# # Rebalancing the prologue and the hand-over to the second layer: weight split shared with GpSimd, earlier fold matmuls, reordered tail on ScalarE, VectorE and TensorE

A Trainium2 kernel in raw Bass, reviewed for correctness before it was run.

## The reference

~~~python
import numpy as np
import jax
import jax.numpy as jnp
def _softmax(x, axis=-1):
    return jax.nn.softmax(x, axis=axis)
def _gelu(x):
    return jax.nn.gelu(x, approximate=True)
def _silu(x):
    return jax.nn.silu(x)
def _sigmoid(x):
    return jax.nn.sigmoid(x)
def _layernorm(x, axis=-1, eps=1e-05):
    m = jnp.mean(x, axis=axis, keepdims=True)
    v = jnp.var(x, axis=axis, keepdims=True)
    return (x - m) / jnp.sqrt(v + eps)
def _scatter_add(tgt, idx, src, axis=0):
    return tgt.at[idx].add(src)
def _segment_sum(src, seg, n):
    return jax.ops.segment_sum(src, seg, n)
kernel_name = 'mk_adaln_ffn_d2_seqx_r8_5d3135'
def setup_inputs(seed: int=0):
    np.random.seed(seed)
    _w = jnp.asarray
    def _rec_inputs():
        import jax
        import jax.numpy as jnp
        _rk = jax.random.key(seed)
        x = -0.000125 + 0.9999 * jax.random.normal(jax.random.fold_in(_rk, 1), (128, 32, 512), jnp.float32)
        _lenS = 32 - jax.random.randint(jax.random.fold_in(_rk, 7), (128,), 0, max(1, 32 // 4) + 1, jnp.int32)
        _lenS2 = 32 - jax.random.randint(jax.random.fold_in(_rk, 8), (128,), 0, max(1, 32 // 4) + 1, jnp.int32)
        cond_128 = 0.0061147 + 1.02565 * jax.random.normal(jax.random.fold_in(_rk, 11), (128, 128), jnp.float32)
        fside_S_0 = -0.022604 + 0.987366 * jax.random.normal(jax.random.fold_in(_rk, 12), (32,), jnp.float32)
        return (x, cond_128, fside_S_0)
    x, cond_128, fside_S_0 = _rec_inputs()
    def _L0_cond_setup():
        import jax, jax.numpy as jnp
        import numpy as np
        K = 8
        T = 1.0
        D_EMBD = 128
        IN_C = 32
        OUT_C = 32
        BS = 32
        H = 512
        HID = 128
        key = jax.random.key(seed)
        ks = jax.random.split(key, 10)
        s = lambda fan_in: 1.0 / np.sqrt(fan_in)
        return {'x': jax.random.normal(ks[0], (BS, IN_C, H), dtype=jnp.float32), 'embedding': jax.random.normal(ks[1], (BS, D_EMBD), dtype=jnp.float32), 'W0': jax.random.normal(ks[2], (D_EMBD, HID), dtype=jnp.float32) * s(D_EMBD), 'b0': jnp.zeros((HID,), dtype=jnp.float32), 'W1': jax.random.normal(ks[3], (HID, HID), dtype=jnp.float32) * s(HID), 'b1': jnp.zeros((HID,), dtype=jnp.float32), 'W2': jax.random.normal(ks[4], (HID, K), dtype=jnp.float32) * s(HID), 'b2': jnp.zeros((K,), dtype=jnp.float32), 'weight': jax.random.normal(ks[5], (K, OUT_C, IN_C, 1), dtype=jnp.float32) * s(IN_C), 'bias_k': jax.random.normal(ks[6], (K, OUT_C), dtype=jnp.float32) * 0.1}
    _L0_cond_all = _L0_cond_setup()
    _L0_cond_in = {k: v for k, v in _L0_cond_all.items() if k in ('W0', 'b0', 'W1', 'b1', 'W2', 'b2', 'weight', 'bias_k')}
    del _L0_cond_all
    def _L0_ffn_setup():
        import math
        import jax, jax.numpy as jnp
        import numpy as np
        SCALING = 16.0 / 32.0
        def real_fourier_orthogonal_multiply(c):
            n = c.shape[-1]
            sqrt_n = math.sqrt(n)
            pair_scale = math.sqrt(n / 2.0)
            max_f = (n - 1) // 2
            work = c.astype(jnp.float32)
            dc = (work[..., 0] * sqrt_n)[..., None].astype(jnp.complex64)
            cos = work[..., 1:1 + 2 * max_f:2] * pair_scale
            sin = work[..., 2:2 + 2 * max_f:2] * pair_scale
            mid = (cos - 1j * sin).astype(jnp.complex64)
            parts = [dc, mid]
            if n % 2 == 0:
                parts.append((work[..., -1] * sqrt_n)[..., None].astype(jnp.complex64))
            spectrum = jnp.concatenate(parts, axis=-1)
            return jnp.fft.irfft(spectrum, n=n, axis=-1).astype(c.dtype)
        key = jax.random.key(seed)
        ks = jax.random.split(key, 9)
        B, S, D_in, D_out, R0, R1, E = (4, 256, 512, 512, 32, 8, 3)
        x = jax.random.normal(ks[0], (B, S, D_in), dtype=jnp.float32)
        W_base = jax.random.normal(ks[1], (D_out, D_in), dtype=jnp.float32) * 0.02
        b_base = jax.random.normal(ks[2], (D_out,), dtype=jnp.float32) * 0.02
        enc0 = jax.random.normal(ks[3], (R0, D_in), dtype=jnp.float32) * 0.02
        enc1 = jax.random.normal(ks[4], (R1, D_in), dtype=jnp.float32) * 0.02
        coefs0 = jax.random.normal(ks[5], (E, D_out, R0), dtype=jnp.float32) * 0.02
        coefs1 = jax.random.normal(ks[6], (E, D_out, R1), dtype=jnp.float32) * 0.02
        mask0 = jax.random.randint(ks[7], (E, D_out, R0), 0, 2).astype(bool)
        mask1 = jax.random.randint(ks[8], (E, D_out, R1), 0, 2).astype(bool)
        return dict(x=x, W_base=W_base, b_base=b_base, enc0=enc0, enc1=enc1, coefs0=coefs0, coefs1=coefs1, mask0=mask0, mask1=mask1)
    _L0_ffn_all = _L0_ffn_setup()
    _L0_ffn_in = {k: v for k, v in _L0_ffn_all.items() if k in ('W_base', 'b_base', 'enc0', 'enc1', 'coefs0', 'coefs1', 'mask0', 'mask1')}
    del _L0_ffn_all
    def _L1_cond_setup():
        import jax, jax.numpy as jnp
        import numpy as np
        from jax import lax
        N, C_IN, L = (32, 32, 512)
        C_OUT, K, GROUPS = (32, 9, 4)
        C_DIM, PAD, STRIDE = (128, 4, 1)
        key = jax.random.key(seed)
        k1, k2, k3, k4, k5 = jax.random.split(key, 5)
        x = jax.random.normal(k1, (N, C_IN, L), dtype=jnp.float32)
        c = jax.random.normal(k2, (N, C_DIM), dtype=jnp.float32)
        weight = jax.random.normal(k3, (C_OUT, C_IN // GROUPS, K), dtype=jnp.float32)
        c_weight = jax.random.normal(k4, (C_OUT, C_DIM), dtype=jnp.float32)
        bias = jax.random.normal(k5, (C_OUT,), dtype=jnp.float32)
        return {'x': x, 'c': c, 'weight': weight, 'c_weight': c_weight, 'bias': bias}
    _L1_cond_all = _L1_cond_setup()
    _L1_cond_in = {k: v for k, v in _L1_cond_all.items() if k in ('weight', 'c_weight')}
    del _L1_cond_all
    def _L1_ffn_setup():
        import jax, jax.numpy as jnp
        import numpy as np
        EPS = 1e-05
        def weight_quant(w):
            s = jnp.clip(jnp.mean(jnp.abs(w)), EPS, None)
            wq = jnp.clip(jnp.round(w / s), -1.0, 1.0) * s
            return w + jax.lax.stop_gradient(wq - w)
        def act_quant(x):
            scale = 127.0 / jnp.clip(jnp.max(jnp.abs(x), axis=-1, keepdims=True), EPS, None)
            xq = jnp.clip(jnp.round(x * scale), -128.0, 127.0) / scale
            return x + jax.lax.stop_gradient(xq - x)
        def bitlinear(x, w):
            return act_quant(x) @ weight_quant(w).T
        key = jax.random.key(seed)
        k0, k1, k2, k3 = jax.random.split(key, 4)
        dim, hidden = (512, 1376)
        B, S = (2, 256)
        x = jax.random.normal(k0, (B, S, dim), dtype=jnp.float32)
        w1 = jax.random.normal(k1, (hidden, dim), dtype=jnp.float32) * 0.02
        w2 = jax.random.normal(k2, (dim, hidden), dtype=jnp.float32) * 0.02
        w3 = jax.random.normal(k3, (hidden, dim), dtype=jnp.float32) * 0.02
        return {'x': x, 'w1': w1, 'w2': w2, 'w3': w3}
    _L1_ffn_all = _L1_ffn_setup()
    _L1_ffn_in = {k: v for k, v in _L1_ffn_all.items() if k in ('w1', 'w2', 'w3')}
    del _L1_ffn_all
    return {'x': x, 'cond_128': cond_128, 'fside_S_0': fside_S_0, 'L0_cond_W0': _L0_cond_in['W0'], 'L0_cond_b0': _L0_cond_in['b0'], 'L0_cond_W1': _L0_cond_in['W1'], 'L0_cond_b1': _L0_cond_in['b1'], 'L0_cond_W2': _L0_cond_in['W2'], 'L0_cond_b2': _L0_cond_in['b2'], 'L0_cond_weight': _L0_cond_in['weight'], 'L0_cond_bias_k': _L0_cond_in['bias_k'], 'L0_ffn_W_base': _L0_ffn_in['W_base'], 'L0_ffn_b_base': _L0_ffn_in['b_base'], 'L0_ffn_enc0': _L0_ffn_in['enc0'], 'L0_ffn_enc1': _L0_ffn_in['enc1'], 'L0_ffn_coefs0': _L0_ffn_in['coefs0'], 'L0_ffn_coefs1': _L0_ffn_in['coefs1'], 'L0_ffn_mask0': _L0_ffn_in['mask0'], 'L0_ffn_mask1': _L0_ffn_in['mask1'], 'L1_cond_weight': _L1_cond_in['weight'], 'L1_cond_c_weight': _L1_cond_in['c_weight'], 'L1_ffn_w1': _L1_ffn_in['w1'], 'L1_ffn_w2': _L1_ffn_in['w2'], 'L1_ffn_w3': _L1_ffn_in['w3']}
def reference(x, cond_128, fside_S_0, L0_cond_W0, L0_cond_b0, L0_cond_W1, L0_cond_b1, L0_cond_W2, L0_cond_b2, L0_cond_weight, L0_cond_bias_k, L0_ffn_W_base, L0_ffn_b_base, L0_ffn_enc0, L0_ffn_enc1, L0_ffn_coefs0, L0_ffn_coefs1, L0_ffn_mask0, L0_ffn_mask1, L1_cond_weight, L1_cond_c_weight, L1_ffn_w1, L1_ffn_w2, L1_ffn_w3):
    import jax
    import jax.numpy as jnp
    def _L0_cond_ref(x, embedding, W0, b0, W1, b1, W2, b2, weight, bias_k):
        import jax, jax.numpy as jnp
        import numpy as np
        K = 8
        T = 1.0
        D_EMBD = 128
        IN_C = 32
        OUT_C = 32
        BS = 32
        H = 512
        HID = 128
        h = jax.nn.gelu(embedding @ W0 + b0, approximate=False)
        h = jax.nn.gelu(h @ W1 + b1, approximate=False)
        att = jax.nn.softmax((h @ W2 + b2) / T, axis=-1)
        agg_w = jnp.einsum('bk,koi->boi', att, weight[..., 0])
        agg_b = att @ bias_k
        out = jnp.einsum('boi,bih->boh', agg_w, x) + agg_b[:, :, None]
        return out
    def _L0_ffn_ref(x, W_base, b_base, enc0, enc1, coefs0, coefs1, mask0, mask1):
        import math
        import jax, jax.numpy as jnp
        import numpy as np
        SCALING = 16.0 / 32.0
        def real_fourier_orthogonal_multiply(c):
            n = c.shape[-1]
            sqrt_n = math.sqrt(n)
            pair_scale = math.sqrt(n / 2.0)
            max_f = (n - 1) // 2
            work = c.astype(jnp.float32)
            dc = (work[..., 0] * sqrt_n)[..., None].astype(jnp.complex64)
            cos = work[..., 1:1 + 2 * max_f:2] * pair_scale
            sin = work[..., 2:2 + 2 * max_f:2] * pair_scale
            mid = (cos - 1j * sin).astype(jnp.complex64)
            parts = [dc, mid]
            if n % 2 == 0:
                parts.append((work[..., -1] * sqrt_n)[..., None].astype(jnp.complex64))
            spectrum = jnp.concatenate(parts, axis=-1)
            return jnp.fft.irfft(spectrum, n=n, axis=-1).astype(c.dtype)
        base = jnp.einsum('bsd,od->bso', x, W_base) + b_base
        e0 = jnp.einsum('bsd,rd->bsr', x, enc0)
        e1 = jnp.einsum('bsd,rd->bsr', x, enc1)
        w0 = coefs0 * mask0.astype(coefs0.dtype)
        w1 = coefs1 * mask1.astype(coefs1.dtype)
        decoded = jnp.einsum('bsr,eor->ebso', e0, w0) + jnp.einsum('bsr,eor->ebso', e1, w1)
        transformed = real_fourier_orthogonal_multiply(decoded)
        update = transformed.sum(axis=0)
        return base + update * SCALING
    def _L1_cond_ref(x, c, weight, c_weight, bias):
        import jax, jax.numpy as jnp
        import numpy as np
        from jax import lax
        N, C_IN, L = (32, 32, 512)
        C_OUT, K, GROUPS = (32, 9, 4)
        C_DIM, PAD, STRIDE = (128, 4, 1)
        out = lax.conv_general_dilated(x, weight, window_strides=(STRIDE,), padding=[(PAD, PAD)], dimension_numbers=('NCH', 'OIH', 'NCH'), feature_group_count=GROUPS)
        ctx = jnp.einsum('nd,od->no', c, c_weight)
        out = out + ctx[:, :, None] + bias[None, :, None]
        return out
    def _L1_ffn_ref(x, w1, w2, w3):
        import jax, jax.numpy as jnp
        import numpy as np
        EPS = 1e-05
        def weight_quant(w):
            s = jnp.clip(jnp.mean(jnp.abs(w)), EPS, None)
            wq = jnp.clip(jnp.round(w / s), -1.0, 1.0) * s
            return w + jax.lax.stop_gradient(wq - w)
        def act_quant(x):
            scale = 127.0 / jnp.clip(jnp.max(jnp.abs(x), axis=-1, keepdims=True), EPS, None)
            xq = jnp.clip(jnp.round(x * scale), -128.0, 127.0) / scale
            return x + jax.lax.stop_gradient(xq - x)
        def bitlinear(x, w):
            return act_quant(x) @ weight_quant(w).T
        h = jax.nn.silu(bitlinear(x, w1)) * bitlinear(x, w3)
        return bitlinear(h, w2)
    x = x + _L0_ffn_ref(_L0_cond_ref(x, cond_128, L0_cond_W0, L0_cond_b0, L0_cond_W1, L0_cond_b1, L0_cond_W2, L0_cond_b2, L0_cond_weight, L0_cond_bias_k), L0_ffn_W_base, L0_ffn_b_base, L0_ffn_enc0, L0_ffn_enc1, L0_ffn_coefs0, L0_ffn_coefs1, L0_ffn_mask0, L0_ffn_mask1)
    x = x + _L1_ffn_ref(_L1_cond_ref(x, cond_128, L1_cond_weight, L1_cond_c_weight, fside_S_0), L1_ffn_w1, L1_ffn_w2, L1_ffn_w3)
    return x
_drawn_inputs = setup_inputs
def setup_inputs(seed=0):
    import zlib
    import numpy as np
    out = dict(_drawn_inputs(seed))
    spreads = {'L0_cond_b0': (0.0, 0.481), 'L0_cond_b1': (0.0, 0.411), 'L0_cond_b2': (0.0, 0.406)}
    factors = {'L0_cond_bias_k': 3.387,
     'L0_ffn_b_base': 3.044,
     'L0_ffn_enc0': 3.667,
     'L0_ffn_enc1': 4.447,
     'L0_ffn_coefs0': 3.658,
     'L0_ffn_coefs1': 4.441}
    for name, (base, spread) in spreads.items():
        noise = np.random.default_rng([zlib.crc32(name.encode()), seed]).standard_normal(out[name].shape)
        drawn = base * np.exp(spread * noise) if base else spread * noise
        out[name] = jnp.asarray(drawn.astype(out[name].dtype))
    for name, factor in factors.items():
        out[name] = (out[name] * factor).astype(out[name].dtype)
    return out
~~~

## The kernel before

This version passed the check below.

Parts that the change does not touch are left out, as marked.

~~~python
import concourse.bass as bass
from concourse import mybir
from contextlib import ExitStack
FP32 = mybir.dt.float32
BF16 = mybir.dt.bfloat16
FP32R = mybir.dt.float32r
ALU = mybir.AluOpType
ACT = mybir.ActivationFunctionType
AX = mybir.AxisListType
P = 128
BATCH, CH, H = 128, 32, 512
PH = 4
Q = H // PH
TB = P // CH
TILES = BATCH // TB
KATT = 8
EXPERTS = 3
RANK = 40
GROUPS, TAPS = 4, 9
GC = CH // GROUPS
SLOTS = TAPS + 2 * (PH - 1)
HID = 1376
HK = (HID + P - 1) // P
HL = HID - (HK - 1) * P
CHUNKS = [(0, 464), (464, 464), (928, 448)]
NC = len(CHUNKS)
CW = 464
EGROUPS = [(0, 4), (4, 8), (8, HK)]
COND_OPS = 3 * P + KATT + CH + 2
COND_ROWS = H + CH + KATT
EPS = 1e-5
MAGIC = 12582912.0
U1 = 4
WEFF_BANKS = (2, 3, 6, 4)
WPARTS = (HK + 1) // 2
LOAD_STEPS = 1
STAGE0 = 21
def build(nc, x, cond_ops, cond_rows, expert_ops, wbT, enc, coefs, masks, fT, convw, fw1, fw3, fw2, out):
    ctx = ExitStack()
    with ctx:
        def sb(name, shape, dt):
            return ctx.enter_context(nc.sbuf_tensor(name, shape, dt))
        def sem(name):
            return ctx.enter_context(nc.semaphore(name))
# ... lines 45 to 55 left out
        REGION = 9664
# ... lines 57 to 73 left out
        hT = cut(HK * P).bitcast(BF16).rearrange("p (s k c) -> p s k c", s=2, k=HK)
        weff = [sb(f"weff{n}", [P, PH, H], FP32R) for n in range(2)]
        yT = [sb(f"yT{n}", [P, PH, P], FP32R) for n in range(2)]
        toep = [sb(f"toep{n}", [P, SLOTS, CH], FP32R) for n in range(2)]
# ... lines 78 to 89 left out
        ones4 = sb("ones4", [TB, 1], FP32)
        ft_sb = x1_all[:, 0:4, :]
        wb_sb = x1_all[:, 4:8, :]
        cf_sb = x1_all[:, 9, 0:EXPERTS * PH * RANK].rearrange("p (e n) -> p e n", e=EXPERTS)
        mcf = x1_all[:, 8, 0:EXPERTS * PH * RANK].rearrange("p (e n) -> p e n", e=EXPERTS)
        cfs = x1_all[:, 10, 0:2 * PH * RANK].rearrange("p (a n) -> p a n", a=2)
        mk_sb = x1_all[:, 15, H // 2:H // 2 + EXPERTS * PH * RANK // 4].bitcast(mybir.dt.uint8).rearrange("p (e n) -> p e n", e=EXPERTS)
        co_sb = x1_all[:, 12, 0:COND_OPS]
        cond_sb, w0_sb, w1c_sb = (co_sb[:, n * P:(n + 1) * P] for n in range(3))
# ... lines 99 to 111 left out
        bb_sb, fs_sb, b2_sb = cr_sb[:, 0:H], cr_sb[:, H:H + CH], cr_sb[:, H + CH:COND_ROWS]
        enc_sb = x1_all[0:RANK, 14, :]
        g_sb = x1_all[0:RANK, 11, :]
        attT = x1_all[0:KATT, 16, 0:BATCH]
        eo_sb = zq_all[0:KATT, 8:13, :, :].rearrange("p t r c -> p (t r c)").bitcast(FP32)[:, 0:CH * CH + CH]
# ... lines 117 to 126 left out
        bbs3 = x1_all[0:1, 15, :].bitcast(BF16)
        bb3 = sb("bb3", [P, H], BF16)
        sel = sb("sel", [P, P], BF16)
        stage = x1_all[:, STAGE0:TILES, :].rearrange("p t n -> p (t n)")[:, 0:PH * HID]
        stage2 = x1_all[:, STAGE0:TILES, :].rearrange("p t n -> p (t n)")[:, 0:HK * H]
        ps = ctx.enter_context(nc.psum_tensor("ps", [P, 8, 512], FP32))
        zqT = ps[:, 7, 0:TB * P // 2].bitcast(BF16)
        gT = ps[:, 4:7, 0:4 * P // 2].bitcast(BF16)
        ld_cond = sem("ld_cond")
        ld_coef = sem("ld_coef")
        ld_fold = sem("ld_fold")
        ld_wb = sem("ld_wb")
        ld_rows1 = sem("ld_rows1")
        ld_exp = sem("ld_exp")
        ld_conv = sem("ld_conv")
        ld_rows = sem("ld_rows")
        consts = sem("consts")
        zeroed = sem("zeroed")
        dve0 = sem("dve0")
        h1_mm, h1_act, h2_mm, h2_act = sem("h1_mm"), sem("h1_act"), sem("h2_mm"), sem("h2_act")
        ctx_mm, logit_mm, exp_act = sem("ctx_mm"), sem("logit_mm"), sem("exp_act")
        attT_mm, aggb_mm, aggw_mm = sem("attT_mm"), sem("aggb_mm"), sem("aggw_mm")
        nmax_done, att_done, attT_done, cb_done = sem("nmax_done"), sem("att_done"), sem("attT_done"), sem("cb_done")
        bb_done, cfs_done, g_mm, g_ev = sem("bb_done"), sem("cfs_done"), sem("g_mm"), sem("g_ev")
        weff_sum, weff_high = sem("weff_sum"), sem("weff_high")
        weff_mm, weff_ev, mix_ev = sem("weff_mm"), sem("weff_ev"), sem("mix_ev")
        ctxr_done, ctxb_mm, ctxb_ev, toep_high = sem("ctxr_done"), sem("ctxb_mm"), sem("ctxb_ev"), sem("toep_high")
        ld_w = sem("ld_w")
        w_abs = sem("w_abs")
        pool0 = sem("pool0")
        w_half = sem("w_half")
        w_sign = sem("w_sign")
        w_above = sem("w_above")
        w_free = sem("w_free")
        x_loaded = [sem(f"x_loaded{s}") for s in range(U1)]
        shuffled = [sem(f"shuffled{s}") for s in range(2)]
        yhigh_done = sem("yhigh_done")
        yT_mm, yT_ev = sem("yT_mm"), sem("yT_ev")
        x1_mm, x1_done = sem("x1_mm"), sem("x1_done")
        xhigh_done, xlow_done = sem("xhigh_done"), sem("xlow_done")
        z_mm, zb_done, zmax_done, zmaxT_mm = sem("z_mm"), sem("zb_done"), sem("zmax_done"), sem("zmaxT_mm")
        mixw_zeroed = sem("mixw_zeroed")
        mraw_done, step_done, scale_done = sem("mraw_done"), sem("step_done"), sem("scale_done")
        srep_mm, zs_done, zqn_done = sem("srep_mm"), sem("zs_done"), sem("zqn_done")
        scale1_done = sem("scale1_done")
        zqT_mm, zq_done = sem("zqT_mm"), sem("zq_done")
        steps_kept = sem("steps_kept")
        gpart_done = sem("gpart_done")
        rowdeq_done = sem("rowdeq_done")
        up_mm, gate_done, g_done = sem("up_mm"), sem("gate_done"), sem("g_done")
        gmax_done, gstep_done, gscale_done, gdeq_done = sem("gmax_done"), sem("gstep_done"), sem("gscale_done"), sem("gdeq_done")
# ... lines 178 to 196 left out
        def _(sp):
# ... lines 198 to 202 left out
            sp.dma_start(xs[:, 0], x[0]).then_inc(x_loaded[0], 16)
            sp.dma_start(ft_sb, fT).then_inc(ld_fold, 16)
            sp.dma_start(enc_sb, enc).then_inc(ld_fold, 16)
            sp.dma_start(wb_sb, wbT).then_inc(ld_wb, 16)
            for t in range(1, U1):
                sp.dma_start(xs[:, t], x[t]).then_inc(x_loaded[t], 16)
# ... lines 209 to 238 left out
                sp.dma_start(out[t], x1_all[:, t, :]).then_inc(stored, 16)
            sp.wait_ge(stored, 16 * TILES)
        @block.gpsimd
        def _(pool):
            n = [0]
            def link(ins):
                n[0] += 1
                ins.then_inc(pool0, 1)
                pool.wait_ge(pool0, n[0])
            nc.gpsimd.memset(ones1, 1.0)
            link(nc.gpsimd.memset(ident[:], 0.0))
            link(nc.gpsimd.affine_select(out=ident[:], in_=ident[:], compare_op=ALU.not_equal, fill=1.0,
                                         base=0, pattern=[[-1, P]], channel_multiplier=1))
            nc.gpsimd.nop().then_inc(consts, 1)
            nc.gpsimd.memset(bb3[:], 0.0)
            nc.gpsimd.memset(rows3.bitcast(FP32), 0.0)
            nc.gpsimd.memset(toep_raw, 0.0)
            nc.gpsimd.memset(ones4[:], 1.0)
            link(nc.gpsimd.memset(sel[:], 0.0))
            nc.gpsimd.memset(sel[0:3, :], 1.0)
            nc.gpsimd.tensor_copy(identb[:], ident[:])
            nc.gpsimd.memset(x1p[0][:], 0.0)
            nc.gpsimd.memset(x1p[1][:], 0.0)
            link(nc.gpsimd.memset(wsum[:], 0.0))
            nc.gpsimd.nop().then_inc(zeroed, 1)
            for w in range(3):
                parts = weight_parts(w)
                pool.wait_ge(w_abs, PH * w + len(parts))
                link(nc.gpsimd.partition_all_reduce(wtot[:, w, :], wsum[:, w, :], P, bass.bass_isa.ReduceOp.add))
                for i in range(1, len(parts)):
                    link(nc.gpsimd.tensor_tensor(wtot[:, w, 0:1], wtot[:, w, 0:1], wtot[:, w, i:i + 1], ALU.add))
                link(nc.gpsimd.tensor_scalar(wmean[:, w:w + 1], wtot[:, w, 0:1], 1.0 / (H * HID), EPS,
                                             ALU.mult, ALU.max))
                link(nc.gpsimd.tensor_scalar(whalf[:, w:w + 1], wmean[:, w:w + 1], -0.5, None, ALU.mult))
                nc.gpsimd.nop().then_inc(w_half, 1)
                for i, (rows, src, dst, width) in enumerate(parts):
                    link(nc.gpsimd.tensor_scalar(neg[0:rows, 0:width], src, whalf[0:rows, w:w + 1], None, ALU.is_lt))
                    pool.wait_ge(w_above, PH * w + i + 1)
                    link(nc.gpsimd.tensor_tensor(dst, dst, neg[0:rows, 0:width], ALU.subtract))
                    nc.gpsimd.nop().then_inc(w_free, 1)
        @block.scalar
        def _(act):
            def raw_parts(w):
                src = (fw1, fw3, fw2)[w]
                if w < 2:
                    return [(stage[:, r * HID:(r + 1) * HID], src[:, r, :], r + 1) for r in range(PH)]
                parts = [(stage2[:, k * H:(k + 2) * H].rearrange("p (k n) -> p k n", n=H),
                          src[k * P:(k + 2) * P, :].rearrange("(k p) n -> p k n", p=P),
                          min(PH, -(-(k + 2) * H // HID))) for k in range(0, HK - 1, 2)]
                return parts + [(stage2[0:HL, (HK - 1) * H:HK * H], src[(HK - 1) * P:HID, :], PH)]
            def weight_load(w, done):
# ... lines 290 to 319 left out
            for oq in (2, 3):
                for j in range(TB):
                    mix_copy(nc.scalar.copy, oq, j).then_inc(mix_ev, 1)
            act.wait_ge(ld_rows, 16 * 6)
            act.wait_ge(zeroed, 1)
            weight_load(0, 0)
            for r in range(PH):
                act.wait_ge(weff_sum, r + 1)
                nc.scalar.copy(weff[0][:, r, :], wb_sb[:, r, :]).then_inc(weff_high, 1)
            act.wait_ge(ld_conv, 16 * PH * GROUPS)
            nc.scalar.copy(toep[0][:], toep_raw).then_inc(toep_high, 1)
# ... lines 331 to 340 left out
                                               ACT.Identity, bias=ctxb[:, bass.ds(TB * t + b, 1)])
                ins.then_inc(zb_done, 1)
            def split_x1(k, d):
                t = 4 * k + d
                act.wait_ge(shuffled[d % 2], 16 * TB * (2 * k + d // 2 + 1))
                nc.scalar.copy(x1s[0][:].rearrange("p b q -> p (b q)"),
                               x1p[d % 2][:].rearrange("p b q -> p (b q)")).then_inc(xhigh_done, 1)
            def keep_zq(k, d):
                t = 4 * k + d
                act.wait_ge(zqT_mm, t + 1)
                nc.scalar.nop()
                nc.scalar.copy(zq_all[:, t].rearrange("p r (b c) -> p r b c", b=TB),
                               zqT.rearrange("p (b r c) -> p r b c", b=TB, r=PH)).then_inc(zq_done, 1)
            def act_step1(k, d, bias=True, split=True, keep=True, between=None, after=None):
                if bias:
                    add_bias(k, d - 2)
                if between:
                    between[0](*between[1:])
                if split:
                    split_x1(k, d - 1)
                if keep:
                    keep_zq(k, d - 4)
                if after:
                    after[0](*after[1:])
            between, after = {}, {}
            t = 1
            for w in range(3):
                parts = len(weight_parts(w))
                for i in range(0, parts if w else 0, 2):
                    between[t], after[t] = (weight_sum, w, [i]), (weight_sum, w, [i + 1])
                    t += 1
                for i in range(parts):
                    between[t], after[t] = (weight_sign, w, i), (weight_above, w, i)
                    t += 1
                if w < 2:
                    after[t] = (weight_load, w + 1, PH)
                    t += LOAD_STEPS
            for t in range(1, TILES - 1):
                act_step1(0, t, bias=t > 1, keep=t > 3, between=between.get(t), after=after.get(t))
            def silu(k, u, c):
                t = 2 * k + u
                c0, width = CHUNKS[c]
                bank = 2 * ((NC * u + c) % 2)
                act.wait_ge(up_mm, NC * t + c + 1)
                if c == 0:
                    act.wait_ge(rowdeq_done, t + 1)
                nc.scalar.activation(gate[:, u, c0:c0 + width], ps[:, bank, 0:width], ACT.Silu,
                                     scale=rowdeq[:, u, 0:1]).then_inc(gate_done, 1)
            act_step1(7, 3)
            silu(0, 0, 0)
            act_step1(7, 4, between=(silu, 0, 0, 1))
            act_step1(7, 5, split=False)
            silu(0, 0, 2)
            keep_zq(7, 2)
            keep_zq(7, 3)
            def evacuate(k, u):
                t = 2 * k + u
                s = u % 2
                for e, (k0, k1) in enumerate(EGROUPS):
                    act.wait_ge(hT_mm, NC * t + e + 1)
                    if e == 0 and not (isinstance(k, int) and t < 2):
                        act.wait_ge(down_mm, t - 1)
                    rows = [(P, k0, k1)] if k1 < HK else [(P, k0, k1 - 1), (HL, k1 - 1, k1)]
                    for p, a, b in rows:
                        ins = nc.scalar.copy(hT[0:p, s, a:b, :].rearrange("p k c -> p (k c)"),
                                             gT[0:p, e, (a - k0) * P:(b - k0) * P])
                    ins.then_inc(hT_done, 1)
            def act_step(k, u):
                silu(k, u, 0)
                silu(k, u, 1)
                evacuate(*((k, 0) if u else (k - 1, 1)))
                silu(k, u, 2)
            act_step(0, 1)
            with act.Fori(1, TILES // 2) as k:
                act_step(k, 0)
                act_step(k, 1)
            evacuate(TILES // 2 - 1, 1)
        @block.vector
        def _(dve):
# ... lines 420 to 424 left out
            V = nc.vector
            def evac_y(k, d):
                t = 4 * k + d
                high, low = (part[:].rearrange("p r c -> p (r c)") for part in yT)
                dve.wait_ge(yT_mm, t + 1)
                V.tensor_copy(high, ps[:, d % 2, :]).then_inc(yhigh_done, 1)
                dve.wait_ge(yhigh_done, t + 1)
                V.tensor_tensor(low, ps[:, d % 2, :], high.bitcast(FP32), ALU.subtract).then_inc(yT_ev, 1)
            V.memset(mixw, 0.0).then_inc(mixw_zeroed, 1)
            dve.wait_ge(ld_coef, 32)
            link(V.tensor_tensor(mcf, cf_sb, mk_sb, ALU.mult))
            link(V.tensor_tensor(cfs[:, 1, :], mcf[:, 0, :], mcf[:, 1, :], ALU.add))
            V.tensor_tensor(cfs[:, 0, :], cfs[:, 1, :], mcf[:, 2, :], ALU.add).then_inc(cfs_done, 1)
            dve.wait_ge(logit_mm, 1)
            V.tensor_reduce(nmax, ps[:, 7, 0:KATT], AX.X, ALU.max, negate=True).then_inc(nmax_done, 1)
            dve.wait_ge(exp_act, 1)
            link(V.reciprocal(einv, esum))
            V.tensor_scalar(att, e_sb, einv, None, ALU.mult).then_inc(att_done, 1)
            dve.wait_ge(attT_mm, 1)
            V.tensor_copy(attT, ps[0:KATT, 7, 128:256]).then_inc(attT_done, 1)
            dve.wait_ge(aggb_mm, 1)
            link(V.tensor_copy(cbv, ps[:, 5, 0:2 * CH]))
            v = cbv[:, 0:CH]
            link(V.tensor_copy(cbs[:, 0], v))
            link(V.tensor_tensor(cbr[:, 0], v, cbs[:, 0], ALU.subtract))
            link(V.tensor_copy(cbs[:, 1], cbr[:, 0]))
            link(V.tensor_tensor(cbr[:, 1], cbr[:, 0], cbs[:, 1], ALU.subtract))
            V.tensor_copy(cbs[:, 2], cbr[:, 1]).then_inc(cb_done, 1)
            V.tensor_copy(ctxr, cbv[:, CH:2 * CH].rearrange("p (one c) -> p one c", one=1)
                          .to_broadcast([P, PH, CH])).then_inc(ctxr_done, 1)
            dve.wait_ge(ld_rows1, 16)
            link(V.tensor_copy(bbs, bb_sb))
            link(V.tensor_tensor(bbr[:, 0, :], bb_sb, bbs, ALU.subtract))
            link(V.tensor_copy(bbs2, bbr[:, 0, :]))
            link(V.tensor_tensor(bbr[:, 0, :], bbr[:, 0, :], bbs2, ALU.subtract))
            V.tensor_copy(bbs3[:, 0:H], bbr[:, 0, :]).then_inc(bb_done, 1)
            dve.wait_ge(mixw_zeroed, 1)
            dve.wait_ge(aggw_mm, 1)
            for oq in (0, 1):
                for j in range(TB):
                    mix_copy(V.tensor_copy, oq, j).then_inc(mix_ev, 1)
            dve.wait_ge(g_mm, 1)
            V.tensor_copy(g_sb, ps[0:RANK, 4, :]).then_inc(g_ev, 1)
            dve.wait_ge(ld_wb, 16)
            for r in range(PH):
                dve.wait_ge(weff_mm, r + 1)
                V.tensor_tensor(wb_sb[:, r, :], ps[:, WEFF_BANKS[r], :], wb_sb[:, r, :], ALU.add).then_inc(weff_sum, 1)
            evac_y(0, 0)
            for r in range(PH):
                dve.wait_ge(weff_high, r + 1)
                V.tensor_tensor(weff[1][:, r, :], wb_sb[:, r, :], weff[0][:, r, :].bitcast(FP32),
                                ALU.subtract).then_inc(weff_ev, 1)
            dve.wait_ge(toep_high, 1)
            V.tensor_tensor(toep[1][:], toep_raw, toep[0][:].bitcast(FP32), ALU.subtract)
            dve.wait_ge(ctxb_mm, 1)
            V.tensor_copy(ctxb[:], ps[:, 5, 128:256]).then_inc(ctxb_ev, 1)
            dve.wait_ge(ld_rows, 16 * 6)
            def absmax_z(k, d):
                t = 4 * k + d
                dve.wait_ge(zb_done, t + 1)
                V.tensor_reduce(zmax[:], zb[d % 2], AX.X, ALU.max, apply_absolute_value=True).then_inc(zmax_done, 1)
            def row_scale(k, d):
                t = 4 * k + d
                dve.wait_ge(zmaxT_mm, t + 1)
                V.tensor_reduce(mraw[:], ps[0:TB, 6, 0:P].rearrange("p (r c) -> p c r", r=PH), AX.X,
                                ALU.max).then_inc(mraw_done, 1)
                dve.wait_ge(mraw_done, t + 1)
                V.tensor_scalar(step1[:], mraw[:], EPS, 1.0 / 127.0, ALU.max, ALU.mult).then_inc(step_done, 1)
                dve.wait_ge(step_done, t + 1)
                V.tensor_tensor(stepd[:], step1[:].rearrange("p (one c) -> p one c", one=1).to_broadcast([TB, TB, CH]),
                                ident[0:TB, 0:TB].rearrange("p (b one) -> p b one", one=1)
                                .to_broadcast([TB, TB, CH]), ALU.mult)
                V.reciprocal(scale1[:], step1[:]).then_inc(scale1_done, 1)
                dve.wait_ge(scale1_done, t + 1)
                V.tensor_copy(scale[:], scale1[:].rearrange("p (one c) -> p one c", one=1)
                              .to_broadcast([TB, PH, CH])).then_inc(scale_done, 1)
            def low_x1(k, d):
                t = 4 * k + d
                dve.wait_ge(xhigh_done, t + 1)
                V.tensor_tensor(x1s[1][:], x1p[d % 2][:], x1s[0][:].bitcast(FP32), ALU.subtract).then_inc(xlow_done, 1)
            def add_residual(k, d):
                t = 4 * k + d
                dve.wait_ge(x1_mm, t + 1)
                V.tensor_tensor(x1_all[:, t, :], ps[:, 2 + d % 2, :],
                                xs[:, d % U1].rearrange("p r q -> p (r q)"), ALU.add).then_inc(x1_done, 1)
            def quantise_z(k, d):
                t = 4 * k + d
                dve.wait_ge(srep_mm, t + 1)
# ... lines 513 to 518 left out
                V.tensor_scalar(zqn.rearrange("p b q -> p (b q)"), zs[:].rearrange("p b q -> p (b q)"),
                                MAGIC, MAGIC, ALU.add, ALU.subtract).then_inc(zqn_done, 1)
            def dve_step(k, d, b=True, a=True, c=True, q=True, z=True):
                if q:
                    absmax_z(k, d - 2)
                if b:
                    add_residual(k, d)
                if c:
                    low_x1(k, d - 1)
                if a:
                    evac_y(k, d + 1)
                if z:
                    quantise_z(k, d - 3)
                if q:
                    row_scale(k, d - 2)
            dve_step(0, 0, c=False, q=False, z=False)
            dve_step(0, 1, q=False, z=False)
            dve_step(0, 2, z=False)
            dve_step(0, 3)
            with dve.Fori(0, (STAGE0 - 1) // U1 - 1) as k:
                for u in range(U1):
                    dve_step(k, u + U1)
            for t in range(STAGE0 - 1, TILES - 1):
                if t >= STAGE0 and (t - STAGE0) % 2 == 0:
                    dve.wait_ge(w_free, 2 * PH + 1 + (t - STAGE0) // 2)
                dve_step(0, t)
            def row_factors(k, u):
                t = 2 * k + u
                V.tensor_scalar(rowdeq[:, u, :], wmean[:, 0:2], step[:, bass.ds(t, 1)], None,
                                ALU.mult).then_inc(rowdeq_done, 1)
            def gated(k, u, c):
                t = 2 * k + u
                c0, width = CHUNKS[c]
# ... lines 552 to 562 left out
            def quantise_g(k, u):
# ... lines 564 to 572 left out
                    dve.wait_ge(hT_mm, NC * (t - 1))
                V.tensor_scalar(gmag, g[:, u, :], gst[:, u, 2:3], MAGIC, ALU.mult, ALU.add).then_inc(gmag_done, 1)
                dve.wait_ge(gmag_done, t + 1)
                V.tensor_scalar(gq[:, u, :], gmag, MAGIC, None, ALU.subtract).then_inc(gq_done, 1)
                V.tensor_scalar(gst[:, u, 3:4], gst[:, u, 1:2], wmean[:, 2:3], None, ALU.mult).then_inc(gdeq_done, 1)
            def finish(k, u):
                t = 2 * k + u
                dve.wait_ge(down_mm, t + 1)
                dve.wait_ge(gdeq_done, t + 1)
                V.scalar_tensor_tensor(x1_all[:, t, :], ps[:, 7, :], gst[:, u, 3:4], x1_all[:, t, :],
                                       ALU.mult, ALU.add).then_inc(y_done, 1)
            def dve_step2(k, u, last=False):
                for c in range(NC):
                    gated(k, u, c)
                if not last:
                    row_factors(*((k + 1, 0) if u else (k, 1)))
                quantise_g(k, u)
                finish(*((k, 0) if u else (k - 1, 1)))
            dve.wait_ge(w_free, 2 * PH + WPARTS)
            dve.wait_ge(steps_kept, TILES - 4)
            row_factors(0, 0)
            dve_step(7, 3, a=False)
            dve_step(7, 4, b=False, a=False)
            row_factors(0, 1)
            gated(0, 0, 0)
            dve_step(7, 5, b=False, a=False, c=False)
            gated(0, 0, 1)
            quantise_z(7, 3)
            dve.wait_ge(steps_kept, TILES)
            gated(0, 0, 2)
            quantise_g(0, 0)
            dve_step2(0, 1)
            with dve.Fori(1, TILES // 2 - 1) as k:
                dve_step2(k, 0)
                dve_step2(k, 1)
            dve_step2(TILES // 2 - 1, 0)
            dve_step2(TILES // 2 - 1, 1, last=True)
            finish(TILES // 2 - 1, 1)
        @block.tensor
        def _(pe):
            mm = nc.tensor.matmul
            pe.wait_ge(ld_cond, 16)
            mm(ps[:, 6, 0:BATCH], w0_sb, cond_sb, start=True, stop=True).then_inc(h1_mm, 1)
            pe.wait_ge(consts, 1)
            pe.wait_ge(ld_rows1, 16)
            mm(ps[:, 5, CH:2 * CH], cond_sb, cw_sb, start=True, stop=False)
            mm(ps[:, 5, CH:2 * CH], ones1, fs_sb, start=False, stop=True).then_inc(ctx_mm, 1)
            pe.wait_ge(h1_act, 1)
            mm(ps[:, 6, 128:256], w1c_sb, h1_sb, start=True, stop=True).then_inc(h2_mm, 1)
            pe.wait_ge(h2_act, 1)
            mm(ps[:, 7, 0:KATT], h2_sb, w2c_sb, start=True, stop=False)
            mm(ps[:, 7, 0:KATT], ones1, b2_sb, start=False, stop=True).then_inc(logit_mm, 1)
            pe.wait_ge(att_done, 1)
            nc.tensor.transpose(ps[0:KATT, 7, 128:256], att, ident[:]).then_inc(attT_mm, 1)
            pe.wait_ge(attT_done, 1)
            pe.wait_ge(ld_exp, 16)
            mm(ps[:, 5, 0:CH], attT, bk_sb, start=True, stop=True).then_inc(aggb_mm, 1)
            for o4 in range(CH // 4):
                last = mm(ps[:, o4 // 4, (o4 % 4) * BATCH:(o4 % 4 + 1) * BATCH],
                          kw_sb[:, o4 * P:(o4 + 1) * P], attT, start=True, stop=True)
            last.then_inc(aggw_mm, 1)
            pe.wait_ge(ctxr_done, 1)
            nc.tensor.transpose(ps[:, 5, 128:256], ctxr.rearrange("p r c -> p (r c)"), ident[:]).then_inc(ctxb_mm, 1)
            pe.wait_ge(cfs_done, 1)
            pe.wait_ge(ld_fold, 32)
            for c in range(PH):
                last = mm(ps[0:RANK, 4, :], cfs[:, 0, c * RANK:(c + 1) * RANK], ft_sb[:, c, :],
                          start=(c == 0), stop=(c == PH - 1))
            last.then_inc(g_mm, 1)
            pe.wait_ge(g_ev, 1)
            for r in range(PH):
                mm(ps[:, WEFF_BANKS[r], :], enc_sb[:, r * Q:(r + 1) * Q], g_sb, start=True, stop=True).then_inc(weff_mm, 1)
            pe.wait_ge(mix_ev, 16)
            pe.wait_ge(ld_rows, 16 * 6)
            def mix(k, d):
                t = 4 * k + d
                o = ps[:, d % 2, :]
                pe.wait_ge(x_loaded[d % U1], 16 * (k + d // U1 + 1))
                if not (isinstance(k, int) and t < 2):
                    pe.wait_ge(yT_ev, t - 1)
                rows = rows3[:, bass.ds(t * P, P)].rearrange("p (one c) -> p one c", one=1).to_broadcast([P, PH, P])
                mm(o, sel[:], rows, start=True, stop=False)
                for r in range(PH):
                    last = mm(o[:, r * P:(r + 1) * P], xs[:, d % U1, r, :], mixw[:, t, :],
                              start=False, stop=(r == PH - 1))
                last.then_inc(yT_mm, 1)
            def ffn0(k, d):
                t = 4 * k + d
                o = ps[:, 2 + d % 2, :]
                pe.wait_ge(yT_ev, t + 1)
                if not (isinstance(k, int) and t < 2):
                    pe.wait_ge(x1_done, t - 1)
                mm(o, sel[:], bb3[:], start=True, stop=False)
                for r in range(PH):
                    if isinstance(k, int) and t == 0:
                        pe.wait_ge(weff_ev, r + 1)
                    for n, (yn, wn) in enumerate(((0, 0), (0, 1), (1, 0))):
                        last = mm(o, yT[yn][:, r, :], weff[wn][:, r, :],
                                  start=False, stop=(r == PH - 1 and n == 2))
                last.then_inc(x1_mm, 1)
            def conv(k, d):
                t = 4 * k + d
                pe.wait_ge(xlow_done, t + 1)
                for dq in (-1, 0, 1):
                    s0 = 2 * PH - 1 - PH * dq
                    for n, (wn, xn) in enumerate(((0, 0), (0, 1), (1, 0))):
                        last = mm(ps[:, 4 + d % 2, :], toep[wn][:, s0:s0 + PH, :].rearrange("p r c -> p (r c)"),
                                  x1s[xn][:, :, 1 + dq:1 + dq + Q], start=(dq == -1 and n == 0), stop=(dq == 1 and n == 2))
                last.then_inc(z_mm, 1)
            def transpose_q(k, d):
                t = 4 * k + d
                pe.wait_ge(zqn_done, t + 1)
                if not (isinstance(k, int) and t < 1):
                    pe.wait_ge(zq_done, t)
                for b in range(TB):
                    last = nc.tensor.transpose(zqT[:, b * P:(b + 1) * P], zqn[:, b, :], identb[:])
                last.then_inc(zqT_mm, 1)
            def transpose_max(k, d):
                t = 4 * k + d
                pe.wait_ge(zmax_done, t + 1)
                nc.tensor.transpose(ps[0:TB, 6, 0:P], zmax[:], ident[:]).then_inc(zmaxT_mm, 1)
            def spread_scale(k, d):
                t = 4 * k + d
                pe.wait_ge(scale_done, t + 1)
                mm(ps[:, 6, P + TB:P + TB + 1], stepd[:].rearrange("p b c -> p (b c)"), ones4[:], start=True, stop=True)
                nc.tensor.transpose(ps[:, 6, P:P + TB], scale[:].rearrange("p r c -> p (r c)"),
                                    ident[0:TB, 0:TB]).then_inc(srep_mm, 1)
            def pe_step(k, d, c=True, q=True, z=True, tq=True):
                ffn0(k, d)
                if tq:
                    transpose_q(k, d - 4)
                if q:
                    transpose_max(k, d - 2)
                mix(k, d + 1)
                if z:
                    spread_scale(k, d - 3)
                if c:
                    conv(k, d - 1)
            mix(0, 0)
            pe_step(0, 0, c=False, q=False, z=False, tq=False)
            pe_step(0, 1, q=False, z=False, tq=False)
            pe_step(0, 2, z=False, tq=False)
            pe_step(0, 3, tq=False)
            with pe.Fori(0, TILES // U1 - 2) as k:
                for u in range(U1):
                    pe_step(k, u + U1)
            for u in range(U1 - 1):
                pe_step(TILES // U1 - 1, u)
            def up(k, u, c):
                t = 2 * k + u
                c0, width = CHUNKS[c]
                bank = 2 * ((NC * u + c) % 2)
                if not (isinstance(k, int) and NC * t + c < 2):
                    pe.wait_ge(g_done, NC * t + c - 1)
                for r in range(PH):
                    for half in range(2):
                        last = mm(ps[:, bank + half, 0:width], zq_all[:, t, r, :],
                                  up_q[half][:, r, c0:c0 + width], start=(r == 0), stop=(r == PH - 1))
                last.then_inc(up_mm, 1)
            def transpose_g(k, u):
                t = 2 * k + u
                pe.wait_ge(gq_done, t + 1)
                for e, (k0, k1) in enumerate(EGROUPS):
                    if not (isinstance(k, int) and t < 1):
                        pe.wait_ge(hT_done, NC * (t - 1) + e + 1)
                    for c in range(k0, k1):
                        w = P if c < HK - 1 else HL
                        last = nc.tensor.transpose(gT[0:w, e, (c - k0) * P:(c - k0 + 1) * P], gq[:, u, c * P:c * P + w], identb[:])
                    last.then_inc(hT_mm, 1)
            def down(k, u):
                t = 2 * k + u
                if not (isinstance(k, int) and t < 1):
                    pe.wait_ge(y_done, t)
                for e, (k0, k1) in enumerate(EGROUPS):
                    pe.wait_ge(hT_done, NC * t + e + 1)
                    for c in range(k0, k1):
                        w = P if c < HK - 1 else HL
                        last = mm(ps[:, 7, :], hT[0:w, u, c, :], down_q[0:w, c, :],
                                  start=(c == 0), stop=(c == HK - 1))
                last.then_inc(down_mm, 1)
            def pe_step2(k, u):
                before = (k, 0) if u else (k - 1, 1)
                up(k, u, 0)
                up(k, u, 1)
                transpose_g(*before)
                up(k, u, 2)
                down(*before)
            pe.wait_ge(w_free, 2 * PH + WPARTS)
            ffn0(7, 3)
            transpose_q(7, -1)
            transpose_max(7, 1)
            pe.wait_ge(yT_ev, TILES)
            up(0, 0, 0)
            spread_scale(7, 0)
            conv(7, 2)
            pe.wait_ge(x1_done, TILES)
            up(0, 0, 1)
            transpose_q(7, 0)
            transpose_max(7, 2)
            spread_scale(7, 1)
            conv(7, 3)
            up(0, 0, 2)
            transpose_q(7, 1)
            transpose_max(7, 3)
            spread_scale(7, 2)
            up(0, 1, 0)
            transpose_q(7, 2)
            spread_scale(7, 3)
            up(0, 1, 1)
            transpose_q(7, 3)
            transpose_g(0, 0)
            up(0, 1, 2)
            down(0, 0)
            with pe.Fori(1, TILES // 2) as k:
                pe_step2(k, 0)
                pe_step2(k, 1)
            transpose_g(TILES // 2 - 1, 1)
            down(TILES // 2 - 1, 1)
def fourier():
    import numpy as np
    n = np.arange(H)
    f = np.zeros((H, H))
    f[0] = np.sqrt(H) / H
    for k in range(1, (H - 1) // 2 + 1):
        angle = 2 * np.pi * ((k * n) % H) / H
        f[2 * k - 1] = np.sqrt(H / 2.0) * 2 / H * np.cos(angle)
        f[2 * k] = np.sqrt(H / 2.0) * 2 / H * np.sin(angle)
    f[H - 1] = np.sqrt(H) / H * np.where(n % 2, -1.0, 1.0)
    return (f * 0.5).astype(np.float32)
def kernel(**inputs):
    import numpy as np
    import concourse.bacc as bacc
    from concourse.bass_utils import run_bass_kernel_spmd
    a = {k: np.asarray(v) for k, v in inputs.items()}
# ... lines 807 to 810 left out
    def per_expert(c0, c1):
        c = np.concatenate([c0, c1], axis=-1)
        return c.reshape(EXPERTS, PH, P, RANK).transpose(2, 0, 1, 3).reshape(P, EXPERTS, PH * RANK)
    arrays = {
        "x": phase(a["x"]).reshape(TILES, P, PH, Q),
# ... lines 816 to 828 left out
    }
    nc = bacc.Bacc("TRN2", target_bir_lowering=False, num_devices=1)
    feeds, args = {}, []
    for name, m in arrays.items():
        feeds["in_" + name] = np.ascontiguousarray(m)
        args.append(nc.dram_tensor("in_" + name, m.shape, mybir.dt.from_np(m.dtype), kind="ExternalInput").ap())
    args.append(nc.dram_tensor("out", (TILES, P, H), FP32, kind="ExternalOutput").ap())
# ... lines 836 to 840 left out
~~~

## The change

The change shortens the start-up and the transition between the two layers. GpSimd takes two of the four low-part subtractions of the folded weight. The Fourier fold runs on TensorE before the large attention-weight product, and the second mix is issued ahead of the first FFN product. In the transition, gating of the first tile is interleaved earlier with the last quantisation steps, and TensorE places up-projections where it would otherwise wait for VectorE.

~~~diff
--- before.py
+++ after.py
@@ -148,9 +148,9 @@
         attT_mm, aggb_mm, aggw_mm = sem("attT_mm"), sem("aggb_mm"), sem("aggw_mm")
         nmax_done, att_done, attT_done, cb_done = sem("nmax_done"), sem("att_done"), sem("attT_done"), sem("cb_done")
         bb_done, cfs_done, g_mm, g_ev = sem("bb_done"), sem("cfs_done"), sem("g_mm"), sem("g_ev")
         weff_sum, weff_high = sem("weff_sum"), sem("weff_high")
-        weff_mm, weff_ev, mix_ev = sem("weff_mm"), sem("weff_ev"), sem("mix_ev")
+        weff_mm, weff_ev, weff_ev_pool, mix_ev = sem("weff_mm"), sem("weff_ev"), sem("weff_ev_pool"), sem("mix_ev")
         ctxr_done, ctxb_mm, ctxb_ev, toep_high = sem("ctxr_done"), sem("ctxb_mm"), sem("ctxb_ev"), sem("toep_high")
         ld_w = sem("ld_w")
         w_abs = sem("w_abs")
         pool0 = sem("pool0")
@@ -260,8 +260,12 @@
             nc.gpsimd.memset(x1p[0][:], 0.0)
             nc.gpsimd.memset(x1p[1][:], 0.0)
             link(nc.gpsimd.memset(wsum[:], 0.0))
             nc.gpsimd.nop().then_inc(zeroed, 1)
+            for r in (2, 3):
+                pool.wait_ge(weff_high, r + 1)
+                nc.gpsimd.tensor_tensor(weff[1][:, r, :], wb_sb[:, r, :], weff[0][:, r, :].bitcast(FP32),
+                                        ALU.subtract).then_inc(weff_ev_pool, 1)
             for w in range(3):
                 parts = weight_parts(w)
                 pool.wait_ge(w_abs, PH * w + len(parts))
                 link(nc.gpsimd.partition_all_reduce(wtot[:, w, :], wsum[:, w, :], P, bass.bass_isa.ReduceOp.add))
@@ -362,9 +366,9 @@
                     keep_zq(k, d - 4)
                 if after:
                     after[0](*after[1:])
             between, after = {}, {}
-            t = 1
+            t = 2
             for w in range(3):
                 parts = len(weight_parts(w))
                 for i in range(0, parts if w else 0, 2):
                     between[t], after[t] = (weight_sum, w, [i]), (weight_sum, w, [i + 1])
@@ -388,10 +392,9 @@
                                      scale=rowdeq[:, u, 0:1]).then_inc(gate_done, 1)
             act_step1(7, 3)
             silu(0, 0, 0)
             act_step1(7, 4, between=(silu, 0, 0, 1))
-            act_step1(7, 5, split=False)
-            silu(0, 0, 2)
+            act_step1(7, 5, split=False, between=(silu, 0, 0, 2))
             keep_zq(7, 2)
             keep_zq(7, 3)
             def evacuate(k, u):
                 t = 2 * k + u
@@ -457,24 +460,24 @@
             link(V.tensor_tensor(bbr[:, 0, :], bb_sb, bbs, ALU.subtract))
             link(V.tensor_copy(bbs2, bbr[:, 0, :]))
             link(V.tensor_tensor(bbr[:, 0, :], bbr[:, 0, :], bbs2, ALU.subtract))
             V.tensor_copy(bbs3[:, 0:H], bbr[:, 0, :]).then_inc(bb_done, 1)
+            dve.wait_ge(g_mm, 1)
+            V.tensor_copy(g_sb, ps[0:RANK, 4, :]).then_inc(g_ev, 1)
             dve.wait_ge(mixw_zeroed, 1)
             dve.wait_ge(aggw_mm, 1)
             for oq in (0, 1):
                 for j in range(TB):
                     mix_copy(V.tensor_copy, oq, j).then_inc(mix_ev, 1)
-            dve.wait_ge(g_mm, 1)
-            V.tensor_copy(g_sb, ps[0:RANK, 4, :]).then_inc(g_ev, 1)
             dve.wait_ge(ld_wb, 16)
             for r in range(PH):
                 dve.wait_ge(weff_mm, r + 1)
                 V.tensor_tensor(wb_sb[:, r, :], ps[:, WEFF_BANKS[r], :], wb_sb[:, r, :], ALU.add).then_inc(weff_sum, 1)
-            evac_y(0, 0)
-            for r in range(PH):
+            for r in range(2):
                 dve.wait_ge(weff_high, r + 1)
                 V.tensor_tensor(weff[1][:, r, :], wb_sb[:, r, :], weff[0][:, r, :].bitcast(FP32),
                                 ALU.subtract).then_inc(weff_ev, 1)
+            evac_y(0, 0)
             dve.wait_ge(toep_high, 1)
             V.tensor_tensor(toep[1][:], toep_raw, toep[0][:].bitcast(FP32), ALU.subtract)
             dve.wait_ge(ctxb_mm, 1)
             V.tensor_copy(ctxb[:], ps[:, 5, 128:256]).then_inc(ctxb_ev, 1)
@@ -594,13 +597,15 @@
             dve_step(7, 3, a=False)
             dve_step(7, 4, b=False, a=False)
             row_factors(0, 1)
             gated(0, 0, 0)
-            dve_step(7, 5, b=False, a=False, c=False)
             gated(0, 0, 1)
+            absmax_z(7, 3)
+            quantise_z(7, 2)
+            gated(0, 0, 2)
+            row_scale(7, 3)
             quantise_z(7, 3)
             dve.wait_ge(steps_kept, TILES)
-            gated(0, 0, 2)
             quantise_g(0, 0)
             dve_step2(0, 1)
             with dve.Fori(1, TILES // 2 - 1) as k:
                 dve_step2(k, 0)
@@ -626,20 +631,20 @@
             nc.tensor.transpose(ps[0:KATT, 7, 128:256], att, ident[:]).then_inc(attT_mm, 1)
             pe.wait_ge(attT_done, 1)
             pe.wait_ge(ld_exp, 16)
             mm(ps[:, 5, 0:CH], attT, bk_sb, start=True, stop=True).then_inc(aggb_mm, 1)
+            pe.wait_ge(cfs_done, 1)
+            pe.wait_ge(ld_fold, 32)
+            for c in range(PH):
+                last = mm(ps[0:RANK, 4, :], cfs[:, 0, c * RANK:(c + 1) * RANK], ft_sb[:, c, :],
+                          start=(c == 0), stop=(c == PH - 1))
+            last.then_inc(g_mm, 1)
             for o4 in range(CH // 4):
                 last = mm(ps[:, o4 // 4, (o4 % 4) * BATCH:(o4 % 4 + 1) * BATCH],
                           kw_sb[:, o4 * P:(o4 + 1) * P], attT, start=True, stop=True)
             last.then_inc(aggw_mm, 1)
             pe.wait_ge(ctxr_done, 1)
             nc.tensor.transpose(ps[:, 5, 128:256], ctxr.rearrange("p r c -> p (r c)"), ident[:]).then_inc(ctxb_mm, 1)
-            pe.wait_ge(cfs_done, 1)
-            pe.wait_ge(ld_fold, 32)
-            for c in range(PH):
-                last = mm(ps[0:RANK, 4, :], cfs[:, 0, c * RANK:(c + 1) * RANK], ft_sb[:, c, :],
-                          start=(c == 0), stop=(c == PH - 1))
-            last.then_inc(g_mm, 1)
             pe.wait_ge(g_ev, 1)
             for r in range(PH):
                 mm(ps[:, WEFF_BANKS[r], :], enc_sb[:, r * Q:(r + 1) * Q], g_sb, start=True, stop=True).then_inc(weff_mm, 1)
             pe.wait_ge(mix_ev, 16)
@@ -664,9 +669,9 @@
                     pe.wait_ge(x1_done, t - 1)
                 mm(o, sel[:], bb3[:], start=True, stop=False)
                 for r in range(PH):
                     if isinstance(k, int) and t == 0:
-                        pe.wait_ge(weff_ev, r + 1)
+                        pe.wait_ge(*((weff_ev, r + 1) if r < 2 else (weff_ev_pool, r - 1)))
                     for n, (yn, wn) in enumerate(((0, 0), (0, 1), (1, 0))):
                         last = mm(o, yT[yn][:, r, :], weff[wn][:, r, :],
                                   start=False, stop=(r == PH - 1 and n == 2))
                 last.then_inc(x1_mm, 1)
@@ -708,9 +713,10 @@
                     spread_scale(k, d - 3)
                 if c:
                     conv(k, d - 1)
             mix(0, 0)
-            pe_step(0, 0, c=False, q=False, z=False, tq=False)
+            mix(0, 1)
+            ffn0(0, 0)
             pe_step(0, 1, q=False, z=False, tq=False)
             pe_step(0, 2, z=False, tq=False)
             pe_step(0, 3, tq=False)
             with pe.Fori(0, TILES // U1 - 2) as k:
@@ -772,14 +778,14 @@
             spread_scale(7, 1)
             conv(7, 3)
             up(0, 0, 2)
             transpose_q(7, 1)
-            transpose_max(7, 3)
             spread_scale(7, 2)
             up(0, 1, 0)
+            transpose_max(7, 3)
             transpose_q(7, 2)
+            up(0, 1, 1)
             spread_scale(7, 3)
-            up(0, 1, 1)
             transpose_q(7, 3)
             transpose_g(0, 0)
             up(0, 1, 2)
             down(0, 0)
~~~

## The check

The check is the build for the chip, then a run in the instruction-level simulator with its race detector on. The run must end, and the outputs must be finite and agree with the reference within bounds. The ways it can end:

A. it passes
B. a data race: two accesses to the same memory (SBUF, PSUM or DRAM) that nothing orders, a PSUM bank conflict among them
C. a semaphore race: a wait that different increments can meet, or an increment or clear that is not ordered with a wait and can change what the wait sees
D. deadlock or hang: instructions wait on each other for ever, whether the build finds the cycle, the simulator stops, or the run times out
E. NaN or inf turns up in an output or on the way
F. wrong values: finite, but they differ from the reference by more than the check allows
G. a read of memory that was never written or still holds another tile's data, or an access out of bounds
H. the build refuses the kernel: no space, an operand or instruction that the hardware rules do not allow, or a check of the builder such as low-precision accumulation
I. the chip stops the program with an error

## The review, before the run

**Weight split.** GpSimd waits `weff_high` ≥ 3 and ≥ 4, which only ScalarE increments, in order. ScalarE in turn waited `weff_sum`, so `wb_sb` and `weff[0]` are complete when GpSimd reads them. `weff_ev` now reaches 2 and `weff_ev_pool` reaches 2. `ffn0(0, 0)` waits 1, 2 on the first and `r - 1` = 1, 2 on the second. `wb_sb` rows 2 and 3 are `x1_all` tiles 6 and 7. `add_residual` overwrites them only after `x1_mm` ≥ 7, which follows those waits. All operands are in SBUF. An FP32R output from GpSimd is new among the visible code, a small build risk. A hidden wait on `weff_ev` ≥ 4 would hang, but nothing shown suggests one.

**Fold moved up.** `g` uses bank 4, aggw uses banks 0 and 1, and ctxb uses bank 5. `g_ev` still precedes the bank 4 weff product. `ft_sb`, `enc_sb` and `cfs` have their waits. No cycle: VectorE's `g_mm` needs, beyond TensorE's earlier waits, only `cfs_done` and `ld_fold`, and VectorE raises `cfs_done`, `att_done` and `attT_done` before it waits `g_mm`.

**mix(0, 1) before ffn0(0, 0).** It writes bank 1 after `mix_ev` ≥ 16. `evac_y(0, 1)` still follows `add_residual(0, 0)`, so `yT` is not overwritten early.

**ScalarE schedule from t = 2.** Signs fall at 2–5, a load at 6, sums at 7–8, signs at 9–12, a load at 13, sums at 14–16, signs at 17–22. The last is within 30. VectorE at tile 21 waits `w_free` ≥ 9, which ScalarE step 17 enables; tile 29 needs step 21. No cycle.

**Tail, liveness.** `up(0,0,2)` needs `g_done` 1, `up(0,1,0)` needs 2, and `up(0,1,1)` needs 3. `gated(0,0,2)` needs `silu(0,0,2)`, which needs `up(0,0,2)`. `row_scale(7,3)` needs `transpose_max(7,3)`, which needs `absmax_z(7,3)`. Each wait is met by earlier work. `zmax` is protected by `row_scale(7,2)`. `stepd` and `scale` are protected by `quantise_z(7,2)` preceding `row_scale(7,3)`.

**Tail, PSUM bank 6 (least trust).** This bank holds the transposed maxima in `ps[0:TB, 6, 0:P]` and the spread scales and steps in columns 128–132. The Trainium skill's PSUM page says TensorE writing and VectorE reading the same bank and quadrant collide even at disjoint columns.

In the steady state TensorE issues `transpose_max(t)` and then `spread_scale(t-1)`. `quantise_z(t-1)` waits `srep_mm` ≥ t, so it starts after both writes. The next `transpose_max` waits `zmax_done` from an `absmax_z` that comes after `quantise_z` and `row_scale`. The bank therefore alternates strictly, and the old tail kept that order.

The new tail issues `spread_scale(7, 2)`, `up(0, 1, 0)`, then `transpose_max(7, 3)`. VectorE issues `absmax_z(7, 3)`, then `quantise_z(7, 2)`. For tile 30, `quantise_z` needs only `srep_mm` ≥ 31 before its bank 6 reads. For tile 31, `transpose_max` needs `zmax_done` ≥ 32, signalled before `quantise_z(7, 2)` begins. The `up` between them waits `g_done` ≥ 2, from `gated(0, 0, 1)`, which is earlier still.

Nothing therefore orders TensorE's write to partitions 0–3 of bank 6 against VectorE's read of the scales in the same bank. The columns differ, so values may well be right. About eight matmuls of 464 columns usually separate the two in time, but that is timing and no semaphore. A detector working by ordering and by bank should report it. One that compares only bytes, or only simulated overlap, might not.

Later uses of bank 6 are ordered: `spread_scale(7, 3)` waits `scale_done` ≥ 32, and `transpose_g(0, 0)` waits `gq_done`.

**Aliasing.** The earlier `gated(0,0,2)` could matter if `g` shares storage with `zb` or `zqn`. The definitions are not shown.

**Numerics.** Arithmetic is unchanged apart from the engine doing two subtractions.

A 0.25, B 0.62, C 0.01, D 0.03, E 0.01, F 0.02, G 0.01, H 0.04, I 0.01

Forecast: B

## The result

The version failed with a data race.

~~~text
PsumBankConflict: PSUM bank conflict (core 0): PE WRITE(ps) and the earlier DVE READ(ps) both use PSUM bank 6, partitions 0-31, and nothing orders them: the earlier instruction is DVE instruction #450 and engine PE is only synchronized with DVE instructions through #448. Two engines may not access one 2048-byte PSUM bank within the same 32-partition quadrant at the same time, reads included and whether or not their bytes overlap (here partitions 0-127 on DVE and 0-3 on PE): the bank is one single-ported RAM per partition and the hardware does not arbitrate. On trn2 the NEFF runs to completion and NRT reports TRAINIUM_NC_ERROR_TYPE_PSUM_COLLISION (NRT_EXEC_COMPLETED_WITH_ERR, code 1004), a colliding read can return corrupted data and a colliding Activation or DVE write is mostly dropped; measured for every pairing of a PE write, an Activation read or write and a DVE read or write in one block, clean across quadrants and across banks. Order the two with a semaphore wait, or put them on different banks. (neuron-cc's scheduler fences such pairs, in a pass concourse does not run; Tile serializes the accesses to each PSUM bank.)
Prior Instruction I-1718 : DVE TensorCopy out=[dt.float32@step_set+30:[[32, 128], [1, 1]]] in=[dt.float32@ps_set+3204:[[4096, 128], [1, 1]]]  update:S[steps_kept]++1
Current Instruction I-2629 :  PE Matmult wait:S[zmax_done]>=32 out=[dt.float32@ps_set+3072:[[4096, 4], [1, 128]]] in=[dt.float32@ident_set:[[128, 128], [1, 128]], dt.float32@zmax_set:[[4, 128], [1, 4]]] start_tensor_calc=True stop_tensor_calc=True is_transpose=True tile_size=(128, 32) tile_position=(0, 0)  update:S[zmaxT_mm]++1
~~~

## The repair

A later version passed the same check. Against the failing version:

~~~diff
--- before.py
+++ after.py
@@ -775,20 +775,20 @@
             up(0, 0, 1)
             transpose_q(7, 0)
             transpose_max(7, 2)
             spread_scale(7, 1)
             conv(7, 3)
             up(0, 0, 2)
             transpose_q(7, 1)
             spread_scale(7, 2)
             up(0, 1, 0)
+            transpose_q(7, 2)
             transpose_max(7, 3)
-            transpose_q(7, 2)
             up(0, 1, 1)
             spread_scale(7, 3)
             transpose_q(7, 3)
             transpose_g(0, 0)
             up(0, 1, 2)
             down(0, 0)
             with pe.Fori(1, TILES // 2) as k:
                 pe_step2(k, 0)
                 pe_step2(k, 1)
~~~

## Why

**The two accesses.** `ps` has 4096 floats per partition, 512 per bank, so bank 6 starts at 3072. The earlier instruction reads `ps_set+3204`, which is column 132 = `P + TB`, on 128 partitions. That is the column `spread_scale` writes with `ps[:, 6, P + TB:P + TB + 1]`. It copies this column to `step` at offset 30, so it belongs to tile 30, which is (7, 2). It increments `steps_kept`; its line is among those left out, but a read of this column for tile 30 fits `quantise_z(7, 2)`, after its wait on `srep_mm`. The later instruction writes `ps_set+3072`, 4 partitions by 128 columns, and waits `zmax_done` ≥ 32. That is `transpose_max(7, 3)`, tile 31.

**Why the old order was safe.** VectorE's order of these two steps is not new. The old `dve_step(7, 5, ...)` also ran `absmax_z(7, 3)` and then `quantise_z(7, 2)`. On TensorE, however, the old tail issued `transpose_max(7, 3)` before `spread_scale(7, 2)`. `quantise_z(7, 2)` waits `srep_mm` ≥ 31, which `spread_scale(7, 2)` raises to 31. The read therefore came after the bank 6 writes of both steps. That ordering came from program order on TensorE, with no semaphore of its own.

**What the change broke.** The new tail issues `spread_scale(7, 2)`, `up(0, 1, 0)`, `transpose_max(7, 3)`. Once `srep_mm` is 31, VectorE may read bank 6. TensorE goes on to the transpose, and nothing it waits for lies after that read:

- `up(0, 1, 0)` waits `g_done` ≥ 3·1 + 0 − 1 = 2. This is met by `gated(0, 0, 1)`, which precedes `absmax_z(7, 3)` on VectorE.
- `transpose_max(7, 3)` waits `zmax_done` ≥ 32. This is met by `absmax_z(7, 3)`, which precedes `quantise_z(7, 2)`.

So the latest VectorE instruction TensorE has observed is the reduce in `absmax_z(7, 3)`. This fits "only synchronized with DVE instructions through #448", with the copy at #450. The columns differ (0–127 against 132), but bank and first quadrant are the same, which is what the check compares.

**The repair.** It moves one line: `transpose_q(7, 2)` now stands before `transpose_max(7, 3)`. `transpose_q(7, 2)` waits `zqn_done` ≥ 31. That increment hangs on the last instruction of `quantise_z(7, 2)`, so the left-out lines that follow the `srep_mm` wait all precede it in VectorE order. TensorE therefore reaches the transpose only after the bank 6 reads.

This is a cure: the two accesses are ordered by a real semaphore wait, and the version passed. The later steps remain ordered. `row_scale(7, 3)` waits `zmaxT_mm` ≥ 32, and `spread_scale(7, 3)` waits `scale_done` ≥ 32.

**What is not involved.** The GpSimd share of the weight subtraction, the earlier fold matmuls, the early `mix(0, 1)`, the ScalarE schedule from `t = 2` and the new VectorE tail all stay as they were in the version that passed.

**What is not settled.** Instruction #449 is not identified, and the order inside the left-out lines of `quantise_z` is not shown. Whether the failing version's values would have been right is also unknown, since the run stopped at the conflict.

## On a chip

Yes, if the two accesses overlap in time. The Trainium skill's PSUM page says that a TensorE write and a VectorE read in the same bank and quadrant raise a collision error even at disjoint columns, and that colliding readers mostly get wrong data, less of it for smaller footprints; here that could spoil some of tile 30's kept step sizes. Whether they would meet in the same cycles on a chip is not shown; the product `up(0, 1, 0)` stands between `spread_scale(7, 2)` and the transpose on TensorE and delays the transpose.

## The review in hindsight

The review forecast B and named the pair of steps: the write of `transpose_max(7, 3)` against the bank 6 reads of `quantise_z(7, 2)`. The deciding step was to write down what each side waits for, with values. `srep_mm` ≥ 31 no longer covered the transpose, and `zmax_done` ≥ 32 was "signalled before `quantise_z(7, 2)` begins". It also checked that the `up` in between adds no order, since its `g_done` ≥ 2 is met earlier still.

It then treated disjoint columns as no protection, on the ground of the bank and quadrant rule, and that is the rule the tool applied. Its doubt over whether the detector compares banks, bytes or only simulated overlap fits the 0.25 left for A. The read reported is the copy of the step column, where the review's conclusion named the read of the scales; it had listed both scales and steps in columns 128–132.

## What to carry to other kernels

When instructions of one engine are reordered, list the orderings that the old program order supplied for free. Here one wait on `srep_mm` covered the writes of two steps only because `spread_scale(7, 2)` was issued after `transpose_max(7, 3)`. For each PSUM bank, check every pair of engines by bank and 32-partition quadrant, not by column, and find the semaphore wait that orders them. Work between the two accesses that waits only on earlier increments adds time but no order.
